# A change to a kernel

A Trainium2 kernel in raw Bass. Each change is traced through the code before it is run; then its result is given, and at the end why.

## The inputs

From the reference program:

~~~python
kernel_name = 'mk_xattn_ffn_d1_seqx_r2_0e7031'
~~~

The reference program's inputs, by name, type and shape:

~~~text
x: float32 [16, 256, 512]
ctx_1024: float32 [16, 256, 512]
L0_xattn_wq: float32 [512, 512]
L0_xattn_wk: float32 [512, 512]
L0_xattn_wv: float32 [512, 512]
L0_xattn_wo_w: float32 [512, 512]
L0_xattn_wo_b: float32 [512]
L0_ffn_W_in: float32 [512, 2048]
L0_ffn_b_in: float32 [2048]
L0_ffn_W_out: float32 [2048, 512]
L0_ffn_b_out: float32 [512]
~~~

## The kernel

This version passes the check below. Parts that the changes do not touch are left out, as marked.

~~~python
from contextlib import ExitStack
import numpy as np
import concourse.bass as bass
from concourse import mybir
ACT = mybir.ActivationFunctionType
ALU = mybir.AluOpType
AX_X = mybir.AxisListType.X
F32 = mybir.dt.float32
F32R = mybir.dt.float32r
BF16 = mybir.dt.bfloat16
F16 = mybir.dt.float16
I32 = mybir.dt.int32
ABSMAX = bass.bass_isa.ReduceOp.absmax
P = 128
NB, S, D = 16, 256, 512
H, DK = 16, 32
FF = 2048
TOK = NB * S
KC = D // P
NC4 = H // KC
WINDOW = 128
# ... lines 22 to 28 stand in the diff
SUB = TT // P
KEPT = 2
SPILT = NT - KEPT
# ... lines 32 to 45 stand in the diff
    half = D // 2
    inv = (1.0 / np.float32(10000.0) ** (np.arange(half, dtype=np.float32) / np.float32(half))).astype(np.float32)
    ang = np.arange(S, dtype=np.float32)[None, :] * inv[:, None]
    cos, sin = folded(np.cos(ang).astype(np.float32), 1), folded(np.sin(ang).astype(np.float32), 1)
# ... lines 50 to 65 stand in the diff
    ctx_cols = ctx_d.rearrange("(c p) t -> p c t", p=P)
    x1_d = nc.dram_tensor("x1_scratch", [TOK, D], F32, kind="Internal").ap()
    x1_rows = x1_d.rearrange("(n s p) d -> n p s d", p=P, s=2)
# ... lines 69 to 73 left out
    with ExitStack() as ctx:
        def sem(name):
            return ctx.enter_context(nc.semaphore(name))
        def sb(name, shape, dt=F32, where=ctx):
            return where.enter_context(nc.sbuf_tensor(name, shape, dt))
        win_int = sb("win_int", [P, KC, FF], BF16)
        ident = sb("ident", [P, P])
# ... lines 81 to 89 left out
        pa = ExitStack()
# ... lines 91 to 94 left out
        rope = sb("rope", [P, 2, 2, S], F32, pa)
        mask = sb("mask", [P, 3 * P], F32, pa)
        sel = sb("sel", [P, H], F32, pa)
        wo_b = sb("wo_b", [P, D], F32, pa)
        q_st = sb("q_st", [P, H, S], F32R, pa)
        k_st = sb("k_st", [P, H, S], F32R, pa)
        part_hi = {n: sb(n + "_hi", [P, KC, S], F32R, pa) for n in ("q", "k")}
        part_lo = {n: sb(n + "_lo", [P, KC, S], F32R, pa) for n in ("q", "k")}
        v_sb = sb("v_sb", [P, 2, 2, H, DK], F32, pa)
        probs = sb("probs", [P, SLOTS, 2, S], F32, pa)
        t_hi = sb("t_hi", [P, KC, S], F32R, pa)
        t_lo = sb("t_lo", [P, KC, S], F32R, pa)
        ctx_raw = sb("ctx_raw", [P, KC, S], F32, pa)
# ... lines 108 to 130 stand in the diff
        w_s = sb("w_s", [P, 4], F32, pa)
        pa.close()
        pb = ExitStack()
# ... lines 134 to 154 left out
        bank = [ctx.enter_context(nc.psum_tensor(f"bank{i}", [P, 512], F32)) for i in range(8)]
        ring = bank[0:2]
        third = [bank[i] for i in (0, 1, 6, 0, 1, 6, 0, 1, 0, 1, 2, 0, 1, 2, 0, 1)]
        before = [max([m for m in range(n) if third[m] is third[n]], default=None) for n in range(H)]
# ... lines 159 to 165 stand in the diff
        w_hi_done, w_lo_done, const_done, sel_done = sem("w_hi_done"), sem("w_lo_done"), sem("const_done"), sem("sel_done")
        ctx_in, xln_in, xres_in, win_in, x1_out = (sem(n) for n in ("ctx_in", "xln_in", "xres_in", "win_in", "x1_out"))
        ln1_moment, ln1_chain, ln1_norm = sem("ln1_moment"), sem("ln1_chain"), sem("ln1_norm")
        ln2_chain, y2_done, dmax_done, ln2_end = sem("ln2_chain"), sem("y2_done"), sem("dmax_done"), sem("ln2_end")
        xt_mm, xt_hi, xt_lo = sem("xt_mm"), sem("xt_hi"), sem("xt_lo")
        ot_hi, ot_lo = sem("ot_hi"), sem("ot_lo")
        c_hi, c_lo = sem("c_hi"), sem("c_lo")
        v_mm, o_mm, v_done = sem("v_mm"), sem("o_mm"), sem("v_done")
        qk_mm = {n: sem(n + "_mm") for n in ("q", "k")}
        rope_step = {n: sem(f"rope_{n}_step") for n in ("q", "k")}
        hi_done = {n: sem(n + "_hi_done") for n in ("q", "k")}
        lo_done = {n: sem(n + "_lo_done") for n in ("q", "k")}
        stacked = {n: [sem(f"{n}_stacked{i}") for i in range(NC4)] for n in ("q", "k")}
# ... lines 179 to 185 stand in the diff
        passed = sem("passed")
        b_in_sem = [sem(f"xq_in{i}") for i in range(2)]
        wo_raw_in = [sem(f"wo_raw_in{i}") for i in range(2)]
        bset, bset_pool = sem("bset"), sem("bset_pool")
        z_done, z_round, qt_mm, qt_hi, qt_lo = (sem(n) for n in ("z_done", "z_round", "qt_mm", "qt_hi", "qt_lo"))
        h_mm, gelu_done, hmax_done = sem("h_mm"), sem("gelu_done"), sem("hmax_done")
        h_out = [sem(f"h_out{i}") for i in range(4)]
        wo_chain = sem("wo_chain")
        cset, cset_pool = sem("cset"), sem("cset_pool")
        h_in = [sem(f"h_in{i}") for i in range(LOADS)]
        xc_in = [sem(f"xc_in{i}") for i in range(2)]
        xc_b = sem("xc_b")
        hint_done, g_done, ghi_done, glo_done, y_mm, y_done = (
            sem(n) for n in ("hint_done", "g_done", "ghi_done", "glo_done", "y_mm", "y_done"))
        y_out = [sem(f"y_out{i}") for i in range(2)]
        ROPE_OPS = 6
# ... lines 202 to 205 left out
        MAX_COPIES = 2
# ... lines 207 to 215 left out
        def wait(e, s, value):
            if isinstance(value, int) and value <= 0:
                return
            e.wait_ge(s, value)
        def chain(e, s, base, separate=False):
            n = [0]
            def link(ins):
                n[0] += 1
                ins.then_inc(s, 1)
                e.wait_ge(s, base + n[0])
                if separate:
                    apart(e)
# ... lines 228 to 251 left out
        def _(sp):
# ... lines 253 to 269 left out
            def stack_group(n, j, i):
# ... lines 271 to 275 left out
                for r, part in enumerate({"k": (part_hi, part_lo, part_hi), "q": (part_hi, part_hi, part_lo)}[n]):
                    sp.dma_start(STACKS[n][DK * r:DK * (r + 1), KC * i:KC * (i + 1)].bitcast(F32),
                                 part[n][rows].bitcast(F32)).then_inc(stacked[n][i], 16)
            def stack_max(b):
                sp.wait_ge(mT_done, MAX_COPIES * (b + 1))
                for i in range(1, NC4):
                    sp.dma_start(q_st[MROW:P, KC * i:KC * (i + 1)].bitcast(F32),
                                 q_st[MROW:P, 0:KC].bitcast(F32)).then_inc(max_stacked[i - 1], 16)
# ... lines 284 to 288 left out
            sp.dma_start(ident[:], t["c_ident"]).then_inc(ident_in, 16)
            sp.dma_start(sel[:], t["c_sel"]).then_inc(ident_in, 16)
            sp.dma_start(weight_stage["wk"][:, :, 0:S], wsrc["wk"][:, :, 0:S]).then_inc(wk_in[0], 16)
            load_ctx(0)
            sp.dma_start(weight_stage["wk"][:, :, S:D], wsrc["wk"][:, :, S:D]).then_inc(wk_in[1], 16)
            sp.dma_start(weight_stage["wq"], wsrc["wq"]).then_inc(w_in["wq"], 16)
# ... lines 295 to 302 stand in the diff
            load_ctx(1)
            load_win(0)
            sp.wait_ge(w_lo_done, 3)
            sp.dma_start(weight_stage["wo"], wsrc["wo"]).then_inc(w_in["wo"], 16)
            def stack_part(n, i, r, part):
                sp.dma_start(STACKS[n][DK * r:DK * (r + 1), KC * i:KC * (i + 1)].bitcast(F32),
                             part[n][DK * i:DK * (i + 1)].bitcast(F32)).then_inc(stacked[n][i], 16)
            sp.wait_ge(hi_done["k"], 1)
            for i in range(NC4):
                stack_part("k", i, 0, part_hi)
                stack_part("k", i, 2, part_hi)
            sp.wait_ge(lo_done["k"], KC)
# ... lines 315 to 320 left out
            sp.wait_ge(lo_done["q"], KC)
# ... lines 322 to 418 left out
        def _(pe):
            def split3(out, lhs, rhs, first, last):
                (l_hi, l_lo), (r_hi, r_lo) = lhs, rhs
                pe.matmul(out, l_hi, r_hi, start=first, stop=False)
                pe.matmul(out, l_hi, r_lo, start=False, stop=False)
                return pe.matmul(out, l_lo, r_hi, start=False, stop=last)
            def x_transposes(j, s):
# ... lines 426 to 443 stand in the diff
                    pe.wait_ge(rope_step["k"], ROPE_OPS * (j + 1))
                for c in chunks:
                    tok = slice(s * P, (s + 1) * P)
                    mm = split3(kv_bank[s][:], (cT_hi[:, c, tok], cT_lo[:, c, tok]),
                                (w_hi["wv"][:, c], w_lo["wv"][:, c]), c == 0, c == KC - 1)
                if chunks[-1] == KC - 1:
                    mm.then_inc(v_mm, 1)
            def qk_tile(j, which, half):
                src = (t_hi, t_lo) if which == "q" else (cT_hi, cT_lo)
                if which == "k":
                    if half == 0:
                        pe.wait_ge(c_hi, j + 1)
                        pe.wait_ge(c_lo, KC * (j + 1))
                    wait(pe, res_done, 2 * (j - 2) + half - 1)
                    if half == 0:
                        wait(pe, exp_done, H * (j - 1) - 2)
                elif half == 0:
                    pe.wait_ge(xt_hi, 2 * j + 2)
                    pe.wait_ge(xt_lo, 2 * j + 2)
                dst = (kv_bank if which == "k" else q_bank)[half]
                w = "w" + which
                for a in range(2):
                    e = slice((2 * half + a) * P, (2 * half + a + 1) * P)
                    for c in range(KC):
                        mm = split3(dst[:, a * S:(a + 1) * S], (w_hi[w][:, c, e], w_lo[w][:, c, e]),
                                    (src[0][:, c], src[1][:, c]), c == 0, c == KC - 1)
                mm.then_inc(qk_mm[which], 1)
            def o_products(j, has_proj):
                for s in range(2):
                    tok = slice(s * P, (s + 1) * P)
                    pe.wait_ge(ot_hi, 2 * j + s + 1)
# ... lines 475 to 480 stand in the diff
                        pe.wait_ge(res_done, 2 * j)
                    for c in range(KC):
                        parts = ((t_hi, "hi"), (t_hi, "lo"), (t_lo, "hi"))
                        for m, (part, w) in enumerate(parts):
                            mm = pe.matmul(kv_bank[s][:], part[:, c, tok], (w_hi if w == "hi" else w_lo)["wo"][:, c],
                                           start=c == 0 and m == 0, stop=c == KC - 1 and m == 2)
                            if c == KC - 1 and m == 2:
                                mm.then_inc(o_mm, 1)
                            yield
            def scores(b, n):
                if n % KC == 0:
                    for name in ("k", "q"):
# ... lines 493 to 509 stand in the diff
                    pe.wait_ge(mT_done, MAX_COPIES * b + n // 2 + 1)
# ... lines 511 to 517 stand in the diff
                    pe.wait_ge(v_done, 2 * (b + 2) - 1)
                if before[n] is not None:
                    pe.wait_ge(exp_done, H * b + before[n] + 1)
                for kb in range(2):
                    mm = pe.matmul(third[n][:, kb * S:(kb + 1) * S], k_st[:, n, kb * P:(kb + 1) * P],
                                   q_st[:, n], start=True, stop=True)
                mm.then_inc(st_mm, 1)
            def weighted(b, par, i, kb):
                if kb == 0:
# ... lines 527 to 565 stand in the diff
                mm.then_inc(wt_mm, 1)
            pe.wait_ge(ident_in, 32)
            pe.wait_ge(const_done, CONSTS)
            pe.wait_ge(w_lo_done, 1)
            qk_tile(0, "k", 0)
            x_transposes(0, 0)
            x_transposes(0, 1)
            pe.wait_ge(w_lo_done, 2)
            qk_tile(0, "k", 1)
            pe.wait_ge(w_lo_done, 3)
            qk_tile(0, "q", 0)
            qk_tile(0, "q", 1)
            pe.wait_ge(w_lo_done, 4)
            v_tile(0, 0)
            v_tile(0, 1)
            pe.wait_ge(sel_done, 1)
            LAG = 2 * KC - 1
            def step(b, par, has_c, has_o, has_proj, has_xt):
# ... lines 584 to 598 stand in the diff
                        for tile in tiles[n // 2]:
                            tile()
                heavy = o_products(b - 1, has_proj) if has_o else iter(())
# ... lines 602 to 620 stand in the diff
            pe.drain().then_inc(a_done, 1)
            pe.wait_ge(a_done, 4)
            def q_transposes(n, par):
                for u in range(SUB):
# ... lines 625 to 628 left out
                    for c in range(KC):
                        mm = pe.transpose(bank[4 + c][:, u * P:(u + 1) * P], xq[:, par, u, c * P:(c + 1) * P], ident[:])
                mm.then_inc(qt_mm, 1)
            def hidden_chunk(n, par, f):
                wait(pe, gelu_done, FC * n + f - 3)
                for c in range(KC):
                    if f == 0:
                        pe.wait_ge(qt_lo, KC * n + c + 1)
                    for part in (qT_hi, qT_lo):
                        mm = pe.matmul(bank[f % 4][:], win_int[:, c, f * P:(f + 1) * P], part[:, par, c],
# ... lines 639 to 655 left out
            def tile_c(i, par):
                wait(pe, y_done, SUB * (i - 1))
                for f in range(FC):
                    pe.wait_ge(ghi_done, FC * i + f + 1)
                    pe.wait_ge(glo_done, FC * i + f + 1)
                    for u in range(SUB):
                        for part in (g_hi, g_lo):
                            mm = pe.matmul(bank[4 * par + u][:], part[:, f % 4, u * P:(u + 1) * P], wout_int[:, f],
                                           start=f == 0 and part is g_hi, stop=f == FC - 1 and part is g_lo)
                    mm.then_inc(y_mm, 1)
# ... lines 666 to 671 left out
        def _(act):
            def split_hi(which, j, src=roped):
                act.wait_ge(rope_step[which], ROPE_OPS * (j + 1))
                for i in range(NC4):
                    wait(act, stacked[which][i], STAGED * j)
                act.copy(part_hi[which][:], src[:]).then_inc(hi_done[which], 1)
            def ctx_hi(j):
# ... lines 679 to 699 stand in the diff
                    act.wait_ge(qk_mm["q"], 2 * (j + 3))
                tok = slice(s * P, (s + 1) * P)
                act.copy(t_hi[:, :, tok], oT[:, :, tok]).then_inc(ot_hi, 1)
            def v_copy(j, par, s):
                act.wait_ge(v_mm, 2 * j + s + 1)
                act.copy(v_sb[:, par, s], kv_bank[s][:].rearrange("p (h d) -> p h d", h=H)).then_inc(v_done, 1)
            def centre(j, s):
                act.wait_ge(ln2_chain, LN2_OPS * j + 3 * s + 2)
                if s == 0:
                    wait(act, dmax_done, 2 * j - 1)
                act.activation(rt[:, s].rearrange("p c t -> p (c t)"), x_res[:, s], ACT.Identity, bias=mv[:, 1, s, 0:1], scale=-1.0).then_inc(y2_done, 1)
# ... lines 711 to 721 stand in the diff
                act.wait_ge(w_in[n], 16)
                act.copy(w_hi[n][:], weight_stage[n]).then_inc(w_hi_done, 1)
            def wk_hi(half):
                act.wait_ge(wk_in[half], 16)
                e = slice(half * S, (half + 1) * S)
# ... lines 727 to 733 stand in the diff
            xt_lead(0, 1)
            weight_hi("wv")
            act.wait_ge(ident_in, 32)
            act.copy(k_st[MROW:P], sel[MROW:P].rearrange("p (h o) -> p h o", o=1).to_broadcast([P - MROW, H, S])).then_inc(sel_done, 1)
            split_hi("k", 0, oT)
            weight_hi("wo")
            split_hi("q", 0)
            v_copy(0, 0, 0)
# ... lines 742 to 775 stand in the diff
            steps(act, step)
            ot_lead(NB - 1, 0, False)
# ... lines 778 to 784 left out
            def scale_tile(n, par):
                act.wait_ge(b_in_sem[par], 8 * n + (16 if par == 0 else 8))
                for u in range(SUB):
                    col = bass.ds(SUB * n + u, 1)
                    act.activation(xq[:, par, u], xq[:, par, u], ACT.Identity, bias=x_b[:, col],
                                   scale=x_a[:, col]).then_inc(z_done, 1)
# ... lines 791 to 794 left out
            def tile_b(n, par, spilt, more):
                for f in range(FC):
# ... lines 797 to 807 left out
                    act.activation(dst, bank[f % 4][:], ACT.Gelu, bias=b_in[:, f:f + 1],
                                   scale=g_scale[:, f:f + 1]).then_inc(gelu_done, 1)
# ... lines 810 to 852 left out
        def _(dve):
# ... lines 854 to 857 left out
            def ln1_moments(j):
                dve.wait_ge(xln_in, 16 * (j + 1))
                wait(dve, ln1_chain, LN_SC * j)
                link = chain(dve, ln1_moment, LN_ST * j)
                moments(link, x_ln, 0, 0)
                moments(link, x_ln, 0, 1)
                wait(dve, ln1_norm, 2 * j)
                apart(dve)
                link(dve.tensor_scalar(veps[:], mv[:, 0, :, 1], EPS, None, ALU.add))
                rsqrt_seed(dve, link, veps[:], rstd[:])
                assert link.count[0] == LN_ST
            def ln2_moments(j, s):
                dve.wait_ge(res_done, 2 * j + s + 1)
# ... lines 871 to 877 left out
            def residual(j, s):
# ... lines 879 to 881 left out
                dve.tensor_tensor(x_res[:, s], kv_bank[s][:], x_res[:, s], ALU.add).then_inc(res_done, 1)
            def row_maxima(b, n):
# ... lines 884 to 897 stand in the diff
                a, b = (z[:].rearrange("p (c s) -> p c s", c=2) for z in (q_bank if which == "q" else kv_bank))
                cos, sin = rope[:, 0], rope[:, 1]
                s = rope_step[which]
                if half == 0:
                    dve.wait_ge(qk_mm[which], 2 * (j + 1))
                    if which == "k":
                        wait(dve, lo_done["q"], KC * j)
                        wait(dve, dmax_done, 2 * (j - 2))
                    elif not first:
                        dve.wait_ge(lo_done["k"], KC * (j + 1))
                dve.tensor_tensor(rt[:, 0], a, (cos, sin)[half], ALU.mult).then_inc(s, 1)
                dve.tensor_tensor(rt[:, 1], b, (sin, cos)[half], ALU.mult).then_inc(s, 1)
                dve.wait_ge(s, base + 2)
                dve.tensor_tensor(dst[:, 2 * half:2 * half + 2], rt[:, 0], rt[:, 1],
                                  (ALU.subtract, ALU.add)[half]).then_inc(s, 1)
                dve.wait_ge(s, base + 3)
            def rest(src, s, lead, count, done):
                dve.wait_ge(lead, count)
                tok = slice(s * P, (s + 1) * P)
                dve.tensor_tensor(t_lo[:, :, tok], src[s][:].rearrange("p (c t) -> p c t", c=KC),
                                  t_hi[:, :, tok].bitcast(F32), ALU.subtract).then_inc(done, 1)
# ... lines 919 to 929 stand in the diff
                dve.wait_ge(win_in, 16 * (b + 1))
                link = chain(dve, wq_chain, WQ_OPS * b)
                link(dve.tensor_reduce(w_s[:, 0:1], w_raw[:], AX_X, ALU.max, apply_absolute_value=True))
                link(dve.tensor_scalar(w_s[:, 1:2], w_s[:, 0:1], QMIN, None, ALU.max))
                link(dve.reciprocal(w_s[:, 2:3], w_s[:, 1:2]))
                link(dve.tensor_scalar(w_s[:, 3:4], w_s[:, 2:3], 127.0, None, ALU.mult))
                link(dve.tensor_scalar(w_raw[:], w_raw[:], w_s[:, 3:4], MAGIC, ALU.mult, ALU.add))
                wait(dve, wt_mm, b)
                link(dve.tensor_scalar(w_q[:], w_raw[:], MAGIC, None, ALU.subtract))
                link(dve.tensor_copy(win_amax[:, bass.ds(b, 1)], w_s[:, 1:2]))
                assert link.count[0] == WQ_OPS
            ln1_moments(0)
# ... lines 942 to 950 stand in the diff
            dve.tensor_copy(ident_b[:], ident[:]).then_inc(const_done, 1)
            dve.wait_ge(const_done, CONSTS)
            def weight_lo(i, n):
                dve.wait_ge(w_hi_done, i + 1)
                dve.tensor_tensor(w_lo[n][:], weight_stage[n], w_hi[n][:].bitcast(F32), ALU.subtract).then_inc(w_lo_done, 1)
            def ctx_rest(c):
                if c == 0:
                    dve.wait_ge(c_hi, 1)
                dve.tensor_tensor(cT_lo[:, c], ctx_raw[:, c], cT_hi[:, c].bitcast(F32), ALU.subtract).then_inc(c_lo, 1)
            def wk_rest(half):
                dve.wait_ge(w_hi_done, half + 1)
                e = slice(half * S, (half + 1) * S)
                dve.tensor_tensor(w_lo["wk"][:, :, e], weight_stage["wk"][:, :, e], w_hi["wk"][:, :, e].bitcast(F32),
                                  ALU.subtract).then_inc(w_lo_done, 1)
            def q_rest(c):
                if c == 0:
                    dve.wait_ge(hi_done["q"], 1)
                dve.tensor_tensor(part_lo["q"][:, c], roped[:, c], part_hi["q"][:, c].bitcast(F32), ALU.subtract).then_inc(lo_done["q"], 1)
# ... lines 969 to 977 left out
            rotate(0, "k", 1, oT, True)
            weight_lo(3, "wv")
            rotate(0, "q", 0, roped, True)
            rotate(0, "q", 1, roped, True)
            for c in range(KC):
                q_rest(c)
            dve.wait_ge(c_in, 16 * TABLES)
            ln1_moments(1)
# ... lines 986 to 998 stand in the diff
                        for work in between[n // 2]:
                            work()
                split_max(b)
# ... lines 1002 to 1027 stand in the diff
            ln2_moments(NB - 1, 0)
            largest(NB - 1, 0)
            residual(NB - 1, 1)
            ln2_moments(NB - 1, 1)
            link = chain(dve, ln2_end, 0)
            link(dve.tensor_scalar(veps2, ln2_mv[:, :, 1], EPS, None, ALU.add))
# ... lines 1034 to 1063 left out
            def quantise_wout(j, par):
                link = chain(dve, wo_chain, WO_OPS * j)
                col = bass.ds(j, 1)
# ... lines 1067 to 1147 left out
        def _(pool):
            def split_lo(which, j, quarter, src=roped):
# ... lines 1150 to 1152 left out
                pool.tensor_tensor(part_lo[which][:, c], src[:, c], part_hi[which][:, c].bitcast(F32), ALU.subtract).then_inc(lo_done[which], 1)
            def ctx_lo(j, quarter):
# ... lines 1155 to 1157 left out
                pool.tensor_tensor(cT_lo[:, c], ctx_raw[:, c], cT_hi[:, c].bitcast(F32), ALU.subtract).then_inc(c_lo, 1)
            def ot_rest(j, s):
                pool.wait_ge(ot_hi, 2 * j + s + 1)
                tok = slice(s * P, (s + 1) * P)
                pool.tensor_tensor(t_lo[:, :, tok], oT[:, :, tok], t_hi[:, :, tok].bitcast(F32), ALU.subtract).then_inc(ot_lo, 1)
            def bias_x(j):
                pool.wait_ge(xres_in, 16 * (j + 1))
                for s in range(2):
                    pool.tensor_tensor(x_res[:, s], x_res[:, s], wo_b[:], ALU.add).then_inc(xres_b, 1)
            def ln1_scale(j):
                pool.wait_ge(ln1_moment, LN_ST * (j + 1))
                link = chain(pool, ln1_chain, LN_SC * j, separate=True)
# ... lines 1170 to 1180 stand in the diff
                far = probs[:, n % SLOTS].rearrange("p k q -> p (k q)")[:, P:3 * P].rearrange("p (o q) -> p o q", o=2)
                pool.affine_select(out=far, in_=far, compare_op=ALU.is_ge, fill=0.0, base=1 - P,
                                   pattern=[[0, 2], [1, P]], channel_multiplier=1).then_inc(p_ready, 1)
            for c in range(KC):
# ... lines 1185 to 1194 stand in the diff
                    for c in range(KC):
                        split_lo("k", b + 1, c)
# ... lines 1197 to 1202 stand in the diff
                        split_lo("q", b + 1, n - 4)
                    if n in (8, 9, 10, 11) and has_xt:
                        ctx_lo(b + 2, n - 8)
            steps(pool, step)
            pool.wait_ge(ot_lo, 2 * NB)
# ... lines 1208 to 1215 left out
            def bias_tile(i, par):
                pool.wait_ge(xc_in[par], 8 * i + (16 if par == 0 else 8))
                for u in range(SUB):
                    pool.tensor_tensor(xq[:, par, u], xq[:, par, u], b_out[:], ALU.add).then_inc(xc_b, 1)
# ... lines 1220 to 1246 left out
~~~

## The check

Each version is built for the chip and then run in the instruction-level simulator with its race detector on. The run must end, and the outputs must be finite and agree with the reference within bounds. A version can fail by a data race, a semaphore race, a deadlock, NaN or inf, wrong values, a read of memory that it has not written, or a refusal by the build. The simulator fills memory that was never written with NaN and refuses most reads of bytes that still belong to an earlier tile.

## Change 1, to the kernel above

~~~diff
--- before.py
+++ after.py
@@ -22,7 +22,6 @@
 STACK = P // DK
 MROW = 3 * DK
 SLOTS = 8
-HOT = DK + NC4 - 1
 FC = FF // P
 TT = 512
 NT = TOK // TT
@@ -32,14 +31,15 @@
 EPS = 1e-5
 SCORE_SCALE = float(np.sqrt(DK))
 CONSTS = 3
-TABLES = 5
+TABLES = 3
 QMIN = 1e-8
 MAGIC = 1.5 * 2.0 ** 23
-NEG = float(np.finfo(np.float32).min)
+FAR = -1e30
+HIGH = float(np.finfo(np.float32).max)
 LOADS = 8
 RSQRT_SEED = float(0x5F3759DF)
 LN_ST = 7
-LN_SC = 14
+LN_SC = 12
 def folded(a, axis):
     return np.concatenate(np.split(a, 2, axis)[:1] + [np.flip(np.split(a, 2, axis)[1], axis)], axis)
 def constants():
@@ -50,16 +50,13 @@
     lay = lambda a: np.ascontiguousarray(a.reshape(2, P, S).transpose(1, 0, 2).reshape(P, 2 * S).astype(np.float32))
     rope = np.stack([lay(cos), lay(sin)], 1)
     q, k = np.arange(S)[:, None], np.arange(S)[None, :]
-    mask = folded(folded(np.where(np.abs(q - k) <= WINDOW, 0.0, NEG).astype(np.float32), 0), 1)
+    mask = folded(folded(np.where(np.abs(q - k) <= WINDOW, 0.0, FAR).astype(np.float32), 0), 1)
     assert not mask[:P, :P].any() and not mask[P:, P:].any()
     mask = np.concatenate([mask[P:], mask[:P, P:]], 1)
-    hot = np.tile((np.arange(HOT) % NC4 == NC4 - 1).astype(np.float32), (P, 1))
-    row, col = np.arange(P)[:, None], np.arange(P)[None, :]
-    pick = np.stack([row == DK * (col // DK) + i for i in range(NC4)], 1).astype(np.float32)
     sel = np.zeros((P, H), np.float32)
     for h in range(H):
         sel[MROW + h, h] = sel[MROW + H + h, h] = 1.0
-    return {"c_rope": rope, "c_mask": mask, "c_sel": sel, "c_hot": hot, "c_pick": pick, "c_ident": np.eye(P, dtype=np.float32)}
+    return {"c_rope": rope, "c_mask": mask, "c_sel": sel, "c_ident": np.eye(P, dtype=np.float32)}
 def build(nc, t):
     x_d, ctx_d, out_d = t["x"], t["ctxT"], t["out"]
     x_rows = x_d.rearrange("(n s p) d -> n p s d", p=P, s=2)
@@ -108,23 +105,21 @@
         cT_hi = sb("cT_hi", [P, KC, S], F32R, pa)
         cT_lo = sb("cT_lo", [P, KC, S], F32R, pa)
         oT = sb("oT", [P, NC4, S], F32, pa)
-        hot = sb("hot", [P, HOT], F32, pa)
-        pick = sb("pick", [P, NC4, P], F32, pa)
         x_ln = sb("x_ln", [P, 2, D], F32, pa)
         x_res = sb("x_res", [P, 2, D], F32, pa)
         rt = sb("rt", [P, 2, 2, S], F32, pa)
         roped = sb("roped", [P, KC, S], F32, pa)
         w_raw = sb("w_raw", [P, D], F32, pa)
         w_q = sb("w_q", [P, D], BF16, pa)
-        row_max = sb("row_max", [P, 2, H], F32, pa)
+        row_low = sb("row_low", [P, 2, H], F32, pa)
+        den = sb("den", [P, 2, H], F32, pa)
+        den_r = sb("den_r", [P, 2, H], F32, pa)
         neg_max = sb("neg_max", [P, 2, P], F32, pa)
-        den_r = neg_max[:].rearrange("p a q -> p (a q)")
         bn = sb("bn", [P, 2, 2, 6], F32, pa)
         mv = sb("mv", [P, 2, 2, 2], F32, pa)
         veps = sb("veps", [P, 2], F32, pa)
         rstd = sb("rstd", [P, 2], F32, pa)
         nt_t = sb("nt_t", [P, 2], F32, pa)
-        nmr = sb("nmr", [P, 2], F32, pa)
         veps2 = roped[:, 0, 0:2 * NB]
         nt_t2 = roped[:, 1, 0:2 * NB]
         dmax = sb("dmax", [P, 2 * NB], F32, pa)
@@ -159,7 +154,8 @@
         kv_bank = bank[2:4]
         q_bank = bank[4:6]
         pv_bank = bank[6:8]
-        den_bank = q_bank[1]
+        first = [bank[i] for i in (0, 1, 6, 7)]
+        den_wide = roped[:].rearrange("p c s -> p (c s)").rearrange("p (q h r) -> p q h r", q=2, h=H)
         c_in, rope_in, ident_in, b_out_in = sem("c_in"), sem("rope_in"), sem("ident_in"), sem("b_out_in")
         w_in = {n: sem("in_" + n) for n in ("wk", "wq", "wv", "wo")}
         wk_in = [w_in["wk"], sem("in_wk_second")]
@@ -179,7 +175,8 @@
         max_stacked = [sem(f"max_stacked{i}") for i in range(1, NC4)]
         s_mm, max_done, msplit, mT_mm, mT_done = (sem(n) for n in ("s_mm", "max_done", "msplit", "mT_mm", "mT_done"))
         st_mm, exp_done, p_ready, pv_mm = sem("st_mm"), sem("exp_done"), sem("p_ready"), sem("pv_mm")
-        den_mm, den_done, share_mm, oT_out, onorm = (sem(n) for n in ("den_mm", "den_done", "share_mm", "oT_out", "onorm"))
+        sum_done, den_chain, den_done, share_mm, share_out, onorm = (
+            sem(n) for n in ("sum_done", "den_chain", "den_done", "share_mm", "share_out", "onorm"))
         xres_b, res_done = sem("xres_b"), sem("res_done")
         wq_chain, wt_mm, wt_done = sem("wq_chain"), sem("wt_mm"), sem("wt_done")
         a_done = sem("a_done")
@@ -295,8 +292,6 @@
             sp.dma_start(rope[:].rearrange("p a b s -> p a (b s)"), t["c_rope"]).then_inc(rope_in, 16)
             sp.dma_start(weight_stage["wv"], wsrc["wv"]).then_inc(w_in["wv"], 16)
             sp.dma_start(mask[:], t["c_mask"]).then_inc(c_in, 16)
-            sp.dma_start(hot[:], t["c_hot"]).then_inc(c_in, 16)
-            sp.dma_start(pick[:], t["c_pick"]).then_inc(c_in, 16)
             sp.dma_start(wo_b[:], t["wo_b"]).then_inc(c_in, 16)
             sp.dma_start(b_in[:], t["b_in"]).then_inc(c_in, 16)
             load_xln(1)
@@ -426,18 +421,22 @@
                 if s == 0:
                     pe.wait_ge(ln1_norm, 2 * j + 2)
                     wait(pe, wt_done, j - 1)
-                    wait(pe, den_done, j - 1)
+                    wait(pe, share_out, 2 * (j - 1))
                     wait(pe, rope_step["q"], ROPE_OPS * j)
                 for c in range(KC):
                     mm = pe.transpose(q_bank[s][:, c * P:(c + 1) * P], x_ln[:, s, c * P:(c + 1) * P], ident[:])
                 mm.then_inc(xt_mm, 1)
-            def shares(j):
+            def shares(j, has_proj):
+                pe.wait_ge(den_done, j + 1)
+                if not has_proj:
+                    pe.wait_ge(wt_done, j)
                 for half in range(2):
-                    if half == 0:
-                        pe.wait_ge(den_done, j + 1)
-                    pe.wait_ge(oT_out, 2 * j + half + 1)
                     for a in range(2):
-                        mm = pe.matmul(pv_bank[half][:, a * S:(a + 1) * S], pick[:, 2 * half + a], den_r, start=True, stop=True)
+                        i = 2 * half + a
+                        for qb in range(2):
+                            mm = pe.matmul(q_bank[half][:, a * S + qb * P:a * S + (qb + 1) * P],
+                                           den_wide[:, qb, KC * i:KC * (i + 1)].rearrange("p h r -> p (h r)"), ident[:],
+                                           start=True, stop=True)
                     mm.then_inc(share_mm, 1)
             def v_tile(j, s, chunks=range(KC)):
                 if chunks[0] == 0:
@@ -475,6 +474,8 @@
                     pe.wait_ge(ot_lo, 2 * j + s + 1)
                     if s == 0:
                         pe.wait_ge(w_lo_done, 5)
+                    else:
+                        pe.wait_ge(mT_done, MAX_COPIES * (j + 2 if j + 1 < NB else NB))
                     if has_proj:
                         pe.wait_ge(v_done, 2 * (j + 2) + s + 1)
                     else:
@@ -493,17 +494,22 @@
                         pe.wait_ge(stacked[name][n // KC], STAGED * (b + 1))
                 if n < 2:
                     wait(pe, exp_done, H * b)
+                elif n < 4:
+                    wait(pe, onorm, 2 * b)
                 else:
-                    pe.wait_ge(max_done, 2 * (H * b + n - 1))
+                    pe.wait_ge(sum_done, H * b + n - 3)
                 for qb in range(2):
-                    mm = pe.matmul(ring[n % 2][:, qb * S:(qb + 1) * S], q_st[0:MROW, n, qb * P:(qb + 1) * P],
+                    mm = pe.matmul(first[n % 4][:, qb * S:(qb + 1) * S], q_st[0:MROW, n, qb * P:(qb + 1) * P],
                                    k_st[0:MROW, n], start=True, stop=True)
                 mm.then_inc(s_mm, 1)
-            def max_transposes(b):
+            def max_transposes(b, has_proj):
                 pe.wait_ge(msplit, 2 * (b + 1))
-                wait(pe, onorm, 2 * b)
+                if has_proj:
+                    pe.wait_ge(v_done, 2 * (b + 2))
+                else:
+                    pe.wait_ge(res_done, 2 * (b - 1))
                 for qb in range(2):
-                    mm = pe.transpose(pv_bank[1][:, qb * P:(qb + 1) * P], neg_max[:, qb], ident[:])
+                    mm = pe.transpose(kv_bank[1][:, qb * P:(qb + 1) * P], neg_max[:, qb], ident[:])
                 mm.then_inc(mT_mm, 1)
             def scores_t(b, n, has_o):
                 if n in (0, 2):
@@ -511,7 +517,9 @@
                 elif n % KC == 0:
                     pe.wait_ge(max_stacked[n // KC - 1], 16 * (b + 1))
                 if n < 2:
-                    pe.wait_ge(max_done, 2 * H * (b + 1))
+                    pe.wait_ge(sum_done, H * b + 13 + n)
+                elif n == 2:
+                    pe.wait_ge(sum_done, H * b + 15)
                 elif n == 10 and has_o:
                     pe.wait_ge(res_done, 2 * (b - 1) + 1)
                 elif n == 10:
@@ -527,39 +535,21 @@
                     pe.wait_ge(p_ready, H * b + KC * (i + 1))
                     if i == 0:
                         pe.wait_ge(v_done, 2 * (b + 1))
-                        wait(pe, onorm, 2 * b)
                         pe.wait_ge(exp_done, H * b + 6)
                     elif i == 2:
-                        pe.wait_ge(mT_done, MAX_COPIES * (b + 1))
+                        pe.wait_ge(sum_done, H * (b + 1))
                 for c in range(KC):
                     n = KC * i + c
                     mm = pe.matmul(pv_bank[i // 2][DK * c:DK * (c + 1), (i % 2) * S:(i % 2 + 1) * S],
                                    v_sb[:, par, kb, n], probs[:, n % SLOTS, kb], start=kb == 0, stop=kb == 1)
                 if kb == 1:
                     mm.then_inc(pv_mm, 1)
-            def denominators(b, i, kb, has_proj):
-                if i == 0 and kb == 0:
-                    wait(pe, den_done, b)
-                    if has_proj:
-                        pe.wait_ge(rope_step["q"], ROPE_OPS * (b + 2))
-                one_hot = hot[:, NC4 - 1 - i:NC4 - 1 - i + DK]
-                for c in range(KC):
-                    n = KC * i + c
-                    mm = pe.matmul(den_bank[DK * c:DK * (c + 1), 0:S], one_hot, probs[:, n % SLOTS, kb],
-                                   start=i == 0 and kb == 0, stop=i == NC4 - 1 and kb == 1)
-                if kb == 1:
-                    mm.then_inc(den_mm, 1)
-            def clump(b, par, i, has_proj):
+            def clump(b, par, i):
                 for kb in range(2):
                     weighted(b, par, i, kb)
-                for kb in range(2):
-                    denominators(b, i, kb, has_proj)
-            def w_transposes(b, has_proj):
+            def w_transposes(b):
                 pe.wait_ge(wq_chain, WQ_OPS * (b + 1))
-                if has_proj:
-                    pe.wait_ge(rope_step["q"], ROPE_OPS * (b + 2))
-                else:
-                    pe.wait_ge(wt_done, b)
+                pe.wait_ge(share_out, 2 * b + 1)
                 dst = q_bank[0][:].bitcast(BF16)
                 for c in range(KC):
                     mm = pe.transpose(dst[:, c * P:(c + 1) * P], w_q[:, c * P:(c + 1) * P], ident_b[:])
@@ -584,15 +574,12 @@
                 tiles = [[] for _ in range(H // 2)]
                 if has_proj:
                     tiles[0] += [lambda: qk_tile(b + 1, "k", 0)]
-                    tiles[1] += [lambda: qk_tile(b + 1, "k", 1), lambda: x_transposes(b + 1, 0), lambda: x_transposes(b + 1, 1)]
-                if has_o:
-                    tiles[2] += [lambda: shares(b - 1)]
-                if has_proj:
-                    tiles[3] += [lambda: qk_tile(b + 1, "q", 0)]
-                    tiles[4] += [lambda: qk_tile(b + 1, "q", 1)]
-                    tiles[5] += [lambda: v_tile(b + 1, 0)]
-                    tiles[6] += [lambda: v_tile(b + 1, 1, range(2))]
-                    tiles[7] += [lambda: v_tile(b + 1, 1, range(2, KC))]
+                    tiles[1] += [lambda: x_transposes(b + 1, 0), lambda: x_transposes(b + 1, 1), lambda: qk_tile(b + 1, "k", 1)]
+                    tiles[2] += [lambda: qk_tile(b + 1, "q", 0)]
+                    tiles[3] += [lambda: qk_tile(b + 1, "q", 1)]
+                    tiles[4] += [lambda: v_tile(b + 1, 0)]
+                    tiles[5] += [lambda: v_tile(b + 1, 1, range(2))]
+                    tiles[6] += [lambda: v_tile(b + 1, 1, range(2, KC))]
                 for n in range(H):
                     scores(b, n)
                     if n % 2:
@@ -602,19 +589,20 @@
                 def some(count):
                     for _ in range(count):
                         next(heavy, None)
-                some(4)
-                max_transposes(b)
-                some(4)
-                for n, count in enumerate((1, 2, 2, 3, 1, 1, 1, 0, 1, 1, 1, 0, 1, 1, 0, 0)):
+                some(6)
+                max_transposes(b, has_proj)
+                some(6)
+                for n, count in enumerate((2, 2, 2, 2, 1, 1, 1, 1, 0, 0, 0, 0, 0, 0, 0, 0)):
                     scores_t(b, n, has_o)
                     some(count)
                     if n in (7, 11, 15):
-                        clump(b, par, n // KC - 1, has_proj)
+                        clump(b, par, n // KC - 1)
+                    if n == 10:
+                        shares(b, has_proj)
                 assert next(heavy, "none") == "none"
-                w_transposes(b, has_proj)
-                clump(b, par, NC4 - 1, has_proj)
+                w_transposes(b)
+                clump(b, par, NC4 - 1)
             steps(pe, step)
-            shares(NB - 1)
             for _ in o_products(NB - 1, False):
                 pass
             pe.wait_ge(res_done, 2 * NB)
@@ -679,21 +667,16 @@
                 act.wait_ge(ctx_in, 16 * (j + 1))
                 wait(act, v_mm, 2 * j)
                 act.copy(cT_hi[:], ctx_raw[:]).then_inc(c_hi, 1)
-            def norm1(j):
-                act.wait_ge(ln1_chain, LN_SC * (j + 1))
-                for s in range(2):
-                    act.activation(x_ln[:, s], x_ln[:, s], ACT.Identity, bias=nmr[:, s:s + 1],
-                                   scale=rstd[:, s:s + 1]).then_inc(ln1_norm, 1)
             def lead(src, s, done):
                 act.copy(t_hi[:, :, s * P:(s + 1) * P], src[s][:].rearrange("p (c t) -> p c t", c=KC)).then_inc(done, 1)
             def xt_lead(j, s):
                 act.wait_ge(xt_mm, 2 * j + s + 1)
                 lead(q_bank, s, xt_hi)
-            def oT_copy(j, half):
-                act.wait_ge(pv_mm, NC4 * j + 2 * (half + 1))
+            def share_copy(j, half):
+                act.wait_ge(share_mm, 2 * j + half + 1)
                 if half == 0:
                     wait(act, ot_lo, 2 * j)
-                act.copy(oT[:, 2 * half:2 * half + 2].rearrange("p i t -> p (i t)"), pv_bank[half][:]).then_inc(oT_out, 1)
+                act.copy(oT[:, 2 * half:2 * half + 2].rearrange("p i t -> p (i t)"), q_bank[half][:]).then_inc(share_out, 1)
             def ot_lead(j, s, has_q):
                 act.wait_ge(onorm, 2 * (j + 1))
                 if s == 0 and has_q:
@@ -711,11 +694,20 @@
             def max_copy(b, i, c=slice(0, KC)):
                 act.wait_ge(mT_mm, b + 1)
                 act.copy(q_st[MROW:P, KC * i + c.start:KC * i + c.stop, :],
-                         pv_bank[1][MROW:P, 0:S].rearrange("p (o t) -> p o t", o=1).to_broadcast([P - MROW, c.stop - c.start, S])).then_inc(mT_done, 1)
+                         kv_bank[1][MROW:P, 0:S].rearrange("p (o t) -> p o t", o=1).to_broadcast([P - MROW, c.stop - c.start, S])).then_inc(mT_done, 1)
+            def sum_exp(b, n):
+                act.wait_ge(max_done, 2 * (H * b + n + 1))
+                if n == 0:
+                    wait(act, den_chain, b)
+                for qb in range(2):
+                    sc = first[n % 4][:, qb * S:(qb + 1) * S]
+                    ins = act.activation(sc, sc, ACT.Exp, bias=row_low[:, qb, n:n + 1], scale=-1.0,
+                                         accum_out=den[:, qb, n:n + 1])
+                ins.then_inc(sum_done, 1)
             def softmax_exp(b, n):
                 act.wait_ge(st_mm, H * b + n + 1)
                 if n % KC == 0:
-                    wait(act, den_mm, NC4 * b + n // KC - 1)
+                    wait(act, pv_mm, NC4 * b + n // KC - 1)
                 act.activation(probs[:, n % SLOTS].rearrange("p k q -> p (k q)"), third[n][:], ACT.Exp,
                                scale=SCORE_SCALE).then_inc(exp_done, 1)
             def weight_hi(n):
@@ -727,7 +719,6 @@
                 act.copy(w_hi["wk"][:, :, e], weight_stage["wk"][:, :, e]).then_inc(w_hi_done, 1)
             wk_hi(0)
             ctx_hi(0)
-            norm1(0)
             wk_hi(1)
             weight_hi("wq")
             xt_lead(0, 0)
@@ -742,34 +733,46 @@
             v_copy(0, 0, 1)
             ctx_hi(1)
             def step(b, par, has_c, has_o, has_proj, has_xt):
-                if has_proj:
-                    norm1(b + 1)
+                def sums(pair):
+                    sum_exp(b, 2 * pair)
+                    sum_exp(b, 2 * pair + 1)
+                sums(0)
                 if has_proj:
                     xt_lead(b + 1, 0)
                     xt_lead(b + 1, 1)
+                sums(1)
+                sums(2)
+                sums(3)
                 if has_proj:
                     split_hi("k", b + 1)
+                sums(4)
                 if has_o:
                     ot_lead(b - 1, 0, has_proj)
                     ot_lead(b - 1, 1, has_proj)
+                sums(5)
                 if has_proj:
                     v_copy(b + 1, 1 - par, 0)
+                sums(6)
+                if has_proj:
                     v_copy(b + 1, 1 - par, 1)
+                sum_exp(b, 14)
                 max_copy(b, 0, slice(0, 2))
                 max_copy(b, 0, slice(2, KC))
+                sum_exp(b, 15)
                 for n in range(H):
                     softmax_exp(b, n)
                     if n == 4 and has_proj:
                         split_hi("q", b + 1)
                     if n == 8 and has_xt:
                         ctx_hi(b + 2)
+                    if n == 11:
+                        share_copy(b, 0)
                     if n == 12:
-                        oT_copy(b, 0)
+                        share_copy(b, 1)
                     if n == 13 and has_o:
                         centre(b - 1, 0)
                 if has_o:
                     centre(b - 1, 1)
-                oT_copy(b, 1)
                 act.wait_ge(wt_mm, b + 1)
                 act.copy(win_int[:, :, bass.ds(b * P, P)],
                          q_bank[0][:].bitcast(BF16)[:, 0:D].rearrange("p (c f) -> p c f", c=KC)).then_inc(wt_done, 1)
@@ -884,14 +887,14 @@
                 dve.wait_ge(s_mm, H * b + n + 1)
                 apart(dve)
                 for qb in range(2):
-                    sc = ring[n % 2][:, qb * S:(qb + 1) * S]
-                    dve.tensor_tensor_reduce(sc, sc, mask[:, (1 - qb) * P:(1 - qb) * P + S], 1.0, NEG, ALU.add, ALU.max,
-                                             row_max[:, qb, n:n + 1]).then_inc(max_done, 1)
+                    sc = first[n % 4][:, qb * S:(qb + 1) * S]
+                    dve.tensor_tensor_reduce(sc, sc, mask[:, (1 - qb) * P:(1 - qb) * P + S], -SCORE_SCALE, HIGH, ALU.add, ALU.min,
+                                             row_low[:, qb, n:n + 1]).then_inc(max_done, 1)
             def split_max(b):
                 dve.wait_ge(max_done, 2 * H * (b + 1))
-                dve.tensor_scalar(neg_max[:, :, MROW:MROW + H].bitcast(F32R), row_max[:], -1.0, None, ALU.mult).then_inc(msplit, 1)
+                dve.tensor_scalar(neg_max[:, :, MROW:MROW + H].bitcast(F32R), row_low[:], 1.0 / SCORE_SCALE, None, ALU.mult).then_inc(msplit, 1)
                 dve.wait_ge(msplit, 2 * b + 1)
-                dve.scalar_tensor_tensor(out=neg_max[:, :, MROW + H:P].bitcast(F32R), in0=row_max[:], scalar=-1.0,
+                dve.scalar_tensor_tensor(out=neg_max[:, :, MROW + H:P].bitcast(F32R), in0=row_low[:], scalar=1.0 / SCORE_SCALE,
                                          in1=neg_max[:, :, MROW:MROW + H], op0=ALU.mult, op1=ALU.subtract).then_inc(msplit, 1)
             def rotate(j, which, half, dst=roped, first=False):
                 base = ROPE_OPS * j + 3 * half
@@ -919,11 +922,17 @@
             def xt_rest(j, s):
                 rest(q_bank, s, xt_hi, 2 * j + s + 1, xt_lo)
             def invert(b):
-                dve.wait_ge(den_mm, NC4 * (b + 1))
+                dve.wait_ge(sum_done, H * (b + 1))
                 wait(dve, share_mm, 2 * b)
-                dve.reciprocal(den_r, den_bank[:, 0:S]).then_inc(den_done, 1)
+                dve.reciprocal(den_r[:], den[:]).then_inc(den_chain, 1)
+            def widen(b, has_proj):
+                dve.wait_ge(den_chain, b + 1)
+                if has_proj:
+                    dve.wait_ge(lo_done["q"], KC * (b + 2))
+                dve.tensor_copy(den_wide, den_r[:].rearrange("p q (h o) -> p q h o", o=1).to_broadcast([P, 2, H, DK])).then_inc(den_done, 1)
             def normalise(b, half):
-                dve.wait_ge(share_mm, 2 * b + half + 1)
+                dve.wait_ge(share_out, 2 * b + half + 1)
+                dve.wait_ge(pv_mm, NC4 * b + 2 * (half + 1))
                 part = oT[:, 2 * half:2 * half + 2].rearrange("p i t -> p (i t)")
                 dve.tensor_tensor(part, part, pv_bank[half][:], ALU.mult).then_inc(onorm, 1)
             def quantise_win(b):
@@ -942,9 +951,9 @@
             link = chain(dve, ln1_chain, 0)
             for _ in rsqrt(dve, link, veps[:], rstd[:], nt_t[:]):
                 pass
-            link(dve.tensor_tensor(nmr[:], mv[:, 0, :, 0], rstd[:], ALU.mult))
-            link(dve.tensor_scalar(nmr[:], nmr[:], -1.0, None, ALU.mult))
             assert link.count[0] == LN_SC
+            for s in range(2):
+                dve.tensor_scalar(x_ln[:, s], x_ln[:, s], mv[:, 0, s, 0:1], rstd[:, s:s + 1], ALU.subtract, ALU.mult).then_inc(ln1_norm, 1)
             dve.memset(neg_max[:], 0.0).then_inc(const_done, 1)
             dve.memset(magic_c[:], MAGIC).then_inc(const_done, 1)
             dve.wait_ge(ident_in, 32)
@@ -986,13 +995,12 @@
             weight_lo(4, "wo")
             def step(b, par, has_c, has_o, has_proj, has_xt):
                 between = {p: [] for p in range(H // 2)}
-                if has_o:
-                    between[0] += [lambda: invert(b - 1)]
-                    between[5] += [lambda: normalise(b - 1, 0), lambda: normalise(b - 1, 1)]
                 if has_proj:
-                    between[2] += [lambda: xt_rest(b + 1, 0), lambda: xt_rest(b + 1, 1)]
-                    between[3] += [lambda: rotate(b + 1, "k", 0)]
-                    between[4] += [lambda: rotate(b + 1, "k", 1)]
+                    between[1] += [lambda: xt_rest(b + 1, 0), lambda: xt_rest(b + 1, 1)]
+                    between[2] += [lambda: rotate(b + 1, "k", 0)]
+                    between[3] += [lambda: rotate(b + 1, "k", 1)]
+                if has_xt:
+                    between[4] += [lambda: ln1_moments(b + 2)]
                 for n in range(H):
                     row_maxima(b, n)
                     if n % 2:
@@ -1002,26 +1010,25 @@
                 if has_proj:
                     rotate(b + 1, "q", 0)
                     rotate(b + 1, "q", 1)
+                invert(b)
                 if has_o:
                     residual(b - 1, 0)
                     ln2_moments(b - 1, 0)
                 quantise_win(b)
+                widen(b, has_proj)
                 if has_o:
                     residual(b - 1, 1)
                     ln2_moments(b - 1, 1)
+                normalise(b, 0)
+                if has_o:
                     largest(b - 1, 0)
-                if has_xt:
-                    ln1_moments(b + 2)
-                if has_o:
                     largest(b - 1, 1)
+                normalise(b, 1)
             steps(dve, step)
             def ot_rest(j, s):
                 dve.wait_ge(ot_hi, 2 * j + s + 1)
                 tok = slice(s * P, (s + 1) * P)
                 dve.tensor_tensor(t_lo[:, :, tok], oT[:, :, tok], t_hi[:, :, tok].bitcast(F32), ALU.subtract).then_inc(ot_lo, 1)
-            invert(NB - 1)
-            normalise(NB - 1, 0)
-            normalise(NB - 1, 1)
             ot_rest(NB - 1, 0)
             ot_rest(NB - 1, 1)
             residual(NB - 1, 0)
@@ -1170,11 +1177,11 @@
                 apart(pool)
                 for _ in rsqrt(pool, link, veps[:], rstd[:], nt_t[:]):
                     yield
-                link(pool.tensor_tensor(nmr[:], mv[:, 0, :, 0], rstd[:], ALU.mult))
-                yield
-                link(pool.tensor_scalar(nmr[:], nmr[:], -1.0, None, ALU.mult))
                 assert link.count[0] == LN_SC
-                yield
+            def norm1(j):
+                pool.wait_ge(ln1_chain, LN_SC * (j + 1))
+                for s in range(2):
+                    pool.tensor_scalar(x_ln[:, s], x_ln[:, s], mv[:, 0, s, 0:1], rstd[:, s:s + 1], ALU.subtract, ALU.mult).then_inc(ln1_norm, 1)
             def band(b, n):
                 pool.wait_ge(exp_done, H * b + n + 1)
                 apart(pool)
@@ -1185,10 +1192,11 @@
                 split_lo("k", 0, c, oT)
             for c in range(KC):
                 ctx_lo(1, c)
+            for _ in ln1_scale(1):
+                pass
             def step(b, par, has_c, has_o, has_proj, has_xt):
                 if has_proj:
-                    for _ in ln1_scale(b + 1):
-                        pass
+                    norm1(b + 1)
                 if has_o:
                     bias_x(b - 1)
                 if has_proj:
@@ -1197,6 +1205,9 @@
                 if has_o:
                     ot_rest(b - 1, 0)
                     ot_rest(b - 1, 1)
+                if has_xt:
+                    for _ in ln1_scale(b + 2):
+                        pass
                 for n in range(H):
                     band(b, n)
                     if 4 <= n < 8 and has_proj:
~~~

### Trace

1. The diff, hunk by hunk.
- Constants: `TABLES` 5→3, `LN_SC` 14→12, `FAR`/`HIGH` replace `NEG`; `hot`, `pick` and `nmr` go. `row_low`, `den`, `den_r` arrive; `den_wide` aliases `roped`; `first` = banks 0, 1, 6, 7.
- Semaphores: `sum_done`, `den_chain`, `share_out` arrive; `den_mm`, `oT_out` go.
- SP: two table loads go.
- PE: `x_transposes` waits, `shares` onto q_bank, `o_products` wait, four-bank `scores`, `max_transposes` into bank 3, `scores_t` waits, no `denominators`, `w_transposes` waits, tile order.
- ACT: `sum_exp`, `share_copy`, `max_copy` from bank 3, order; `norm1` leaves.
- DVE: min reduction, `invert`/`widen`/`normalise` in-step, `ln1_moments` earlier.
- Pool: `norm1`, `ln1_scale` one block ahead.

2. Tables. `c_in` is raised by mask, wo_b, b_in: 3×16 = `16 * TABLES`. `LN_SC` loses the two `nmr` links in both engines: 14−2 = 12.

3. Arithmetic. Taking the reduce as (in0+in1)·scale, a masked element is about +5.7e30, finite, and the min is −scale·max. `ACT.Exp, bias=row_low, scale=-1.0` then gives exp(scale·s − scale·max), and 0 for masked keys. With `NEG` the product would have overflowed; `FAR` avoids this. `split_max` multiplies by 1/SCORE_SCALE, giving −max, split high and low as before. The printed lines do not define where scale applies; the choice of `FAR` and `HIGH` fits this reading only.

4. First-pass banks. `scores(b,n)` for n≥4 waits `sum_done >= H*b+n-3`: n=4 needs count 16b+1, the sum of n=0 in the same bank; n=15 needs 16b+12, n=11. n=2,3 (banks 6, 7) wait `onorm 2b`, both readers of pv_bank; n<2 waits all exps of b−1. `sum_exp` waits both `max_done` of its n, so DVE and ACT never share a bank. Only the second activation carries the increment: does that cover `den[:,0,n]`? ScalarE is strict FIFO by the Trainium skill's PSUM page, and an attached update fires at completion, so the earlier one is done too.

5. Second-pass banks. `scores_t` n=0 waits 16b+13 (n=12, bank 0), n=1 16b+14 (bank 1), n=2 16b+15 (n=14, bank 6). `weighted` i=2 waits 16b+16, covering bank 7. i=0 writes bank 6 after `exp_done H*b+6`, the exp of n=5. Closed.

6. Bank 3. `max_transposes` waits `v_done 2(b+2)`, the copy (b+1,1). At b=15 it waits `res_done` 28, residual(13,1). `o_products(b-1)` s=1 waits `mT_done` 2(b+1); for j=15 it waits 32. Is that wait reached before the transposes are issued? `some(6)`, `max_transposes`, `some(6)` makes exactly 12 products, all s=0; the 13th comes later. The remaining 2·4+4 = 12 end at 24, so the assert holds. The next k tile half 1 is behind `scores_t` n=2, which waits both copies.

7. `den_wide` over `roped`. 4·256 = 1024 = 2·16·32 fits. `widen(b)` waits `lo_done["q"] KC*(b+2)`, so Pool has finished reading, and `hi_done` precedes that. The next writer, `rotate(b+2,"k")`, waits `qk_mm["k"]`, issued after `shares(b)` on PE. At b=15 the Pool reads were already waited at b=14, and `invert` waits `share_mm` 30. `den` is protected by `wait(act, den_chain, b)`. Closed.

8. `shares`. lhsT is den_wide [128 queries, 4·32], rhs the identity: out[m,n] = den_wide[n,m], head m//32, columns a·256+qb·128. This matches the pv layout. Operands are fp32 and each column range is its own start/stop group. q_bank is free: q rotation precedes `widen` on DVE, and at b=15 `wt_done` is waited; `share_out` of b−1 was waited by `normalise(b-1)`. `w_transposes` waits `share_out 2b+1` before bank 4 is rewritten.

9. `oT`. `share_copy(b,0)` waits `ot_lo 2b`. `normalise(b,0)` waits pv_mm 4b+2 and reads bank 6 while clumps 2 and 3 write bank 7.

10. LN1. Does `ln1_moments(j)` overwrite `mv` before Pool's `norm1(j-1)` has read it? It waits only `ln1_chain LN_SC*j` and `xln_in 16(j+1)` first; `ln1_norm 2j` comes after `moments`. But load j refills the single `x_ln`, which PE reads after `ln1_norm 2j`, so its load must follow `xt_mm`; `xln_in` then orders the reads of `mv`. The load's wait is left out. `rstd` is rewritten only after `ln1_norm 2j`. `ln1_norm` is raised by DVE for 0, then by Pool for 1; `ln1_moments(1)` waits 2, and Pool's scale of 1 waits on it, so the increments are ordered.

11. Deadlock in a middle step, b=5. PE: scores 0–1, k half 0; scores 2–3, x transposes, k half 1. ACT: sums(0), xt leads. DVE: xt_rest after n=3, rotate k after 5 and 7. q tiles follow scores 5 and 7 and need only xt. ACT `ot_lead` after sums(4) needs q half 1, issued after scores 7. v tile 0 after scores 9 needs k rotated: done after n=7. `v_copy(6,1)` precedes sum 14, and its last matmuls follow scores 13. No cycle.

12. Second half. `scores_t` 10 waits residual(4,0), which DVE does before `widen`. `widen(5)` waits Pool's q remainders, done by band 7, which need exps 0–7 only; PE issues those first. Clump 0 at n=7 frees exp 8. `shares` after n=10 waits `widen`; ACT copies after exps 11 and 12. `normalise(5,0)` needs clump 1 at n=11; `largest` needs `centre`, ahead on ACT; `normalise(5,1)` needs clump 3, which waits `wq_chain` and `share_out`, both earlier. Closed.

13. `ln1_moments(b+2)` is now in DVE's first pass after n=9 and needs load b+2. Its data condition, x_transposes(b+1), is met after scores 3. Where SP issues it relative to `stack_max(b)` is left out, so a cycle there is possible but not shown.

14. The end. No `shares(NB-1)` is needed: step 15 does it. `o_products(15)` writes banks 2 and 3 after `ot_hi`, which ACT raises after all exps. `invert` and `normalise` also ran in-step; `onorm` reaches 32 for `ot_lead`.

15. Weighing. No printed line breaks. The riskiest new access is `widen` writing over `roped`, closed by `dve.wait_ge(lo_done["q"], KC * (b + 2))`. What remains is SP's unseen order for `load_xln` and the reduce's scale semantics. The forecast is a pass.

Verdict before the run: it passes the check (chance of passing: 75 in 100).

### Result

The version passed the check.

## Why change 1 passed

A near version was refused by the build:

~~~text
AssertionError: tensor_tensor: in0 and in1 cannot both be in PSUM; an instruction reads at most one non-scalar input from PSUM (copy one to SBUF first)
  line 1020, in _: steps(dve, step)
  line 207, in steps: step(0, 0, False, False, True, True)
  line 1015, in step: normalise(b, 0)
  line 930, in normalise: dve.tensor_tensor(part, pv_bank[half][:], q_bank[half][:], ALU.mult).then_inc(onorm, 1)
~~~

From that version to this one (the hunks that bear on the fault; one other is left out):

~~~diff
--- before.py
+++ after.py
@@ -422,5 +422,5 @@
                     pe.wait_ge(ln1_norm, 2 * j + 2)
                     wait(pe, wt_done, j - 1)
-                    wait(pe, onorm, 2 * (j - 1))
+                    wait(pe, share_out, 2 * (j - 1))
                     wait(pe, rope_step["q"], ROPE_OPS * j)
                 for c in range(KC):
@@ -550,5 +550,5 @@
             def w_transposes(b):
                 pe.wait_ge(wq_chain, WQ_OPS * (b + 1))
-                pe.wait_ge(onorm, 2 * b + 1)
+                pe.wait_ge(share_out, 2 * b + 1)
                 dst = q_bank[0][:].bitcast(BF16)
                 for c in range(KC):
@@ -673,4 +673,9 @@
                 act.wait_ge(xt_mm, 2 * j + s + 1)
                 lead(q_bank, s, xt_hi)
+            def share_copy(j, half):
+                act.wait_ge(share_mm, 2 * j + half + 1)
+                if half == 0:
+                    wait(act, ot_lo, 2 * j)
+                act.copy(oT[:, 2 * half:2 * half + 2].rearrange("p i t -> p (i t)"), q_bank[half][:]).then_inc(share_out, 1)
             def ot_lead(j, s, has_q):
                 act.wait_ge(onorm, 2 * (j + 1))
@@ -761,4 +766,8 @@
                     if n == 8 and has_xt:
                         ctx_hi(b + 2)
+                    if n == 11:
+                        share_copy(b, 0)
+                    if n == 12:
+                        share_copy(b, 1)
                     if n == 13 and has_o:
                         centre(b - 1, 0)
@@ -923,10 +932,8 @@
                 dve.tensor_copy(den_wide, den_r[:].rearrange("p q (h o) -> p q h o", o=1).to_broadcast([P, 2, H, DK])).then_inc(den_done, 1)
             def normalise(b, half):
-                dve.wait_ge(share_mm, 2 * b + half + 1)
+                dve.wait_ge(share_out, 2 * b + half + 1)
                 dve.wait_ge(pv_mm, NC4 * b + 2 * (half + 1))
-                if half == 0:
-                    wait(dve, ot_lo, 2 * b)
                 part = oT[:, 2 * half:2 * half + 2].rearrange("p i t -> p (i t)")
-                dve.tensor_tensor(part, pv_bank[half][:], q_bank[half][:], ALU.mult).then_inc(onorm, 1)
+                dve.tensor_tensor(part, part, pv_bank[half][:], ALU.mult).then_inc(onorm, 1)
             def quantise_win(b):
                 dve.wait_ge(win_in, 16 * (b + 1))
~~~

The likeliest break is in `normalise`. The shares leave the matmul in `q_bank` and the weighted values are in `pv_bank`, so both factors of the product start in PSUM.

The near version multiplied them directly with `dve.tensor_tensor(part, pv_bank[half][:], q_bank[half][:], ALU.mult)`. The build refused it: "in0 and in1 cannot both be in PSUM". The deciding rule is in the message, and the PSUM skill page states it too: a VectorE instruction takes at most one tensor input from PSUM, and the second is read as zeros with no error.

Here `share_copy` moves `q_bank[half]` into `oT` in SBUF on ACT, and `dve.tensor_tensor(part, part, pv_bank[half][:], ALU.mult)` has a single PSUM input. The copy needs its own ordering. It waits `share_mm`, and `wait(act, ot_lo, 2 * j)` keeps it off `oT` until the previous remainders are read. `normalise` waits `share_out` before reading. Since ACT is now the reader of `q_bank`, `x_transposes` and `w_transposes` wait `share_out` instead of `onorm`. The copies stand after exps 11 and 12, and `shares` is issued after `scores_t` 10, so they close no cycle.

The near version never ran, so its ordering is not run.

On a chip. No chip run of this version is shown, and a pass in the simulator leaves that open.

The trace in hindsight. The forecast was right. Steps 8 and 9 carry the relevant ordering: `share_out` 2b+1 before bank 4 is rewritten, `ot_lo` 2b before `oT` is, and `pv_mm` 4b+2 before bank 6 is read. Neither says that `normalise` reads only one PSUM tensor, the point on which the near version failed, and step 15 names `widen` as riskiest instead. The recounts agree: 12 + 12 = 24 products, `share_mm` 30 and `res_done` 28 at b=15. Step 3 rested on a guess about where the reduce applies its scale, and steps 10 and 13 on the left-out SP load. The pass settles these for the simulator only.

To carry over. When a change moves a matmul result to another bank and a VectorE product consumes it, check the memory of both tensor inputs. If a copy to SBUF is added, check that waits guarding the PSUM source follow the new reader.
